# Small Pool memsets interleaved with the indirect row gathers, using a new scratch tensor

A Trainium2 kernel in raw Bass, reviewed for correctness before it was run.

## The reference

~~~python
import numpy as np
import jax
import jax.numpy as jnp
def _softmax(x, axis=-1):
    return jax.nn.softmax(x, axis=axis)
def _gelu(x):
    return jax.nn.gelu(x, approximate=True)
def _silu(x):
    return jax.nn.silu(x)
def _sigmoid(x):
    return jax.nn.sigmoid(x)
def _layernorm(x, axis=-1, eps=1e-05):
    m = jnp.mean(x, axis=axis, keepdims=True)
    v = jnp.var(x, axis=axis, keepdims=True)
    return (x - m) / jnp.sqrt(v + eps)
def _scatter_add(tgt, idx, src, axis=0):
    return tgt.at[idx].add(src)
def _segment_sum(src, seg, n):
    return jax.ops.segment_sum(src, seg, n)
kernel_name = 'mk_gnn_preln_d2_gnn_r8_4cfd62'
def setup_inputs(seed: int=0):
    np.random.seed(seed)
    _w = jnp.asarray
    def _rec_inputs():
        import jax
        import jax.numpy as jnp
        _gk = jax.random.key(seed)
        x = -0.0003713 + 1 * jax.random.normal(jax.random.fold_in(_gk, 1), (6250, 128), jnp.float32)
        src = jax.random.randint(jax.random.fold_in(_gk, 2), (200000,), 0, 6250, jnp.int32)
        dst = jnp.minimum((6250 * jax.random.uniform(jax.random.fold_in(_gk, 3), (200000,)) ** 2.0).astype(jnp.int32), 49999)
        _o = jnp.argsort(dst, stable=True)
        src = src[_o]
        dst = dst[_o]
        edge_attr_64 = 0.000102155 + 1.00015 * jax.random.normal(jax.random.fold_in(_gk, 11), (200000, 64), jnp.float32)
        edge_weight = jax.random.uniform(jax.random.fold_in(_gk, 13), (200000,), jnp.float32, 0.0, 0.999999)
        return (x, src, dst, edge_attr_64, edge_weight)
    x, src, dst, edge_attr_64, edge_weight = _rec_inputs()
    def _L0_gnn_setup():
        import jax, jax.numpy as jnp
        import numpy as np
        N_NODES = 12500
        N_EDGES = 62500
        IN_CH = 128
        EDGE_CH = 64
        def _glorot(key, shape):
            fan_in, fan_out = (shape[0], shape[1])
            lim = (6.0 / (fan_in + fan_out)) ** 0.5
            return jax.random.uniform(key, shape, jnp.float32, -lim, lim)
        key = jax.random.key(seed)
        ks = jax.random.split(key, 14)
        x = jax.random.normal(ks[0], (N_NODES, IN_CH), jnp.float32)
        edge_index = jax.random.randint(ks[1], (2, N_EDGES), 0, N_NODES, jnp.int64)
        edge_attr = jax.random.normal(ks[2], (N_EDGES, EDGE_CH), jnp.float32)
        timestamps = jax.random.uniform(ks[3], (N_EDGES,), jnp.float32)
        We1 = _glorot(ks[4], (EDGE_CH, 2 * EDGE_CH))
        be1 = jnp.zeros((2 * EDGE_CH,), jnp.float32)
        We2 = _glorot(ks[5], (2 * EDGE_CH, IN_CH))
        be2 = jnp.zeros((IN_CH,), jnp.float32)
        Wt = _glorot(ks[6], (1, IN_CH))
        bt = jnp.zeros((IN_CH,), jnp.float32)
        Wn1 = _glorot(ks[7], (2 * IN_CH, IN_CH))
        bn1 = jnp.zeros((IN_CH,), jnp.float32)
        Wn2 = _glorot(ks[8], (IN_CH, IN_CH))
        bn2 = jnp.zeros((IN_CH,), jnp.float32)
        return {'x': x, 'edge_index': edge_index, 'edge_attr': edge_attr, 'timestamps': timestamps, 'We1': We1, 'be1': be1, 'We2': We2, 'be2': be2, 'Wt': Wt, 'bt': bt, 'Wn1': Wn1, 'bn1': bn1, 'Wn2': Wn2, 'bn2': bn2}
    _L0_gnn_all = _L0_gnn_setup()
    _L0_gnn_in = {k: v for k, v in _L0_gnn_all.items() if k in ('We1', 'be1', 'We2', 'be2', 'Wt', 'bt', 'Wn1', 'bn1', 'Wn2', 'bn2')}
    del _L0_gnn_all
    def _L1_gnn_setup():
        import jax, jax.numpy as jnp
        import numpy as np
        N_NODES = 6250
        key = jax.random.key(seed)
        ks = jax.random.split(key, 5)
        d_in, d_out = (128, 128)
        x = jax.random.normal(ks[0], (N_NODES, d_in), dtype=jnp.float32)
        edge_index = jax.random.randint(ks[1], (2, 100000), 0, N_NODES, dtype=jnp.int64)
        W1 = jax.random.normal(ks[2], (d_in, d_out), dtype=jnp.float32) * (1.0 / np.sqrt(d_in))
        b1 = jnp.zeros((d_out,), dtype=jnp.float32)
        W2 = jax.random.normal(ks[3], (d_out, d_out), dtype=jnp.float32) * (1.0 / np.sqrt(d_out))
        b2 = jnp.zeros((d_out,), dtype=jnp.float32)
        return {'x': x, 'edge_index': edge_index, 'W1': W1, 'b1': b1, 'W2': W2, 'b2': b2}
    _L1_gnn_all = _L1_gnn_setup()
    _L1_gnn_in = {k: v for k, v in _L1_gnn_all.items() if k in ('W1', 'b1', 'W2', 'b2')}
    del _L1_gnn_all
    return {'x': x, 'src': src, 'dst': dst, 'edge_attr_64': edge_attr_64, 'edge_weight': edge_weight, 'L0_gnn_We1': _L0_gnn_in['We1'], 'L0_gnn_be1': _L0_gnn_in['be1'], 'L0_gnn_We2': _L0_gnn_in['We2'], 'L0_gnn_be2': _L0_gnn_in['be2'], 'L0_gnn_Wt': _L0_gnn_in['Wt'], 'L0_gnn_bt': _L0_gnn_in['bt'], 'L0_gnn_Wn1': _L0_gnn_in['Wn1'], 'L0_gnn_bn1': _L0_gnn_in['bn1'], 'L0_gnn_Wn2': _L0_gnn_in['Wn2'], 'L0_gnn_bn2': _L0_gnn_in['bn2'], 'L1_gnn_W1': _L1_gnn_in['W1'], 'L1_gnn_b1': _L1_gnn_in['b1'], 'L1_gnn_W2': _L1_gnn_in['W2'], 'L1_gnn_b2': _L1_gnn_in['b2']}
def reference(x, src, dst, edge_attr_64, edge_weight, L0_gnn_We1, L0_gnn_be1, L0_gnn_We2, L0_gnn_be2, L0_gnn_Wt, L0_gnn_bt, L0_gnn_Wn1, L0_gnn_bn1, L0_gnn_Wn2, L0_gnn_bn2, L1_gnn_W1, L1_gnn_b1, L1_gnn_W2, L1_gnn_b2):
    import jax
    import jax.numpy as jnp
    def _L0_gnn_ref(x, edge_index, edge_attr, timestamps, We1, be1, We2, be2, Wt, bt, Wn1, bn1, Wn2, bn2):
        import jax, jax.numpy as jnp
        import numpy as np
        N_NODES = 12500
        N_EDGES = 62500
        IN_CH = 128
        EDGE_CH = 64
        def _glorot(key, shape):
            fan_in, fan_out = (shape[0], shape[1])
            lim = (6.0 / (fan_in + fan_out)) ** 0.5
            return jax.random.uniform(key, shape, jnp.float32, -lim, lim)
        ts = timestamps[:, None]
        ef = jax.nn.relu(edge_attr @ We1 + be1) @ We2 + be2
        tw = jax.nn.sigmoid(ts @ Wt + bt)
        ef = ef * tw
        row, col = (edge_index[0], edge_index[1])
        combined = jnp.concatenate([x[row], ef], axis=1)
        msg = jax.nn.relu(combined @ Wn1 + bn1) @ Wn2 + bn2
        out = jax.ops.segment_sum(msg, col, num_segments=x.shape[0])
        return out + x
    def _L1_gnn_ref(x, edge_index, W1, b1, W2, b2):
        import jax, jax.numpy as jnp
        import numpy as np
        N_NODES = 6250
        src, dst = (edge_index[0], edge_index[1])
        agg = jax.ops.segment_sum(x[src], dst, num_segments=x.shape[0])
        h = x + agg
        h = jax.nn.relu(h @ W1 + b1)
        h = h @ W2 + b2
        return jax.nn.relu(h)
    edge_index = jnp.stack([src, dst])
    h = jnp.maximum(_layernorm(x, axis=-1), 0.0)
    x = x + _L0_gnn_ref(h, edge_index, edge_attr_64, edge_weight, L0_gnn_We1, L0_gnn_be1, L0_gnn_We2, L0_gnn_be2, L0_gnn_Wt, L0_gnn_bt, L0_gnn_Wn1, L0_gnn_bn1, L0_gnn_Wn2, L0_gnn_bn2)
    h = jnp.maximum(_layernorm(x, axis=-1), 0.0)
    x = x + _L1_gnn_ref(h, edge_index, L1_gnn_W1, L1_gnn_b1, L1_gnn_W2, L1_gnn_b2)
    return x
_drawn_inputs = setup_inputs
def setup_inputs(seed=0):
    import zlib
    import numpy as np
    out = dict(_drawn_inputs(seed))
    spreads = {'L0_gnn_be1': (0.0, 0.1),
     'L0_gnn_be2': (0.0, 0.1),
     'L0_gnn_bt': (0.0, 0.65),
     'L0_gnn_bn1': (0.0, 0.1),
     'L0_gnn_bn2': (0.0, 0.1),
     'L1_gnn_b1': (0.0, 2.0),
     'L1_gnn_b2': (0.0, 2.0)}
    factors = {'edge_weight': 45.774, 'L0_gnn_Wt': 7.198}
    for name, (base, spread) in spreads.items():
        noise = np.random.default_rng([zlib.crc32(name.encode()), seed]).standard_normal(out[name].shape)
        drawn = base * np.exp(spread * noise) if base else spread * noise
        out[name] = jnp.asarray(drawn.astype(out[name].dtype))
    for name, factor in factors.items():
        out[name] = (out[name] * factor).astype(out[name].dtype)
    return out
~~~

## The kernel before

This version passed the check below.

Parts that the change does not touch are left out, as marked.

~~~python
from contextlib import ExitStack
import concourse.bass as bass
from concourse import mybir
F32 = mybir.dt.float32
F32R = mybir.dt.float32r
BF16 = mybir.dt.bfloat16
F16 = mybir.dt.float16
I32 = mybir.dt.int32
ALU = mybir.AluOpType
ACT = mybir.ActivationFunctionType
AX = mybir.AxisListType
P = 128
D = 128
K_EDGE = 64
N_NODES = 6250
N_EDGES = 200000
EPS = 1e-5
NT = -(-N_NODES // P)
GT = 7
NG = NT // GT
N_PAD = NT * P
assert NG * GT == NT
TB = 4
BLK = TB * P
RING = 4
NPAIR = -(-N_EDGES // (2 * BLK * RING)) * RING
NBODY = NPAIR // RING
NB = 2 * NPAIR
NTILE = NB * TB
E_PAD = NTILE * P
W_LOG2 = 6
W = 1 << W_LOG2
ACC = N_PAD + W
NBP = 98
NBJ = NB // NBP
assert NBP * NBJ == NB
MAX_SWEEPS = N_PAD // W + 1
FULL_TILES = N_EDGES // P
TAIL = N_EDGES % P
assert TAIL in (0, 32, 64, 96)
CW = 10
TP = NT + NT % 2
CK = CW * TP
VTS = (8, 8, 6, 6, 6, 4, 4, 4, 4, 4, 4, 4)
VT = max(VTS)
VH = VT // 2
CB = 12
NCB = 19
SLOT = CB // RING
NWIN = CB * NCB
NH = NWIN // 2
C_NODES = NWIN * CW
assert CB % RING == 0 and NCB % 2 == 1 and CK <= 512 and NWIN % 2 == 0 and NH <= P and NCB < NBODY
ROUND = 1.5 * 2.0 ** 23
VISIT = 2048
MAX_VISITS = -(-NTILE // min(VTS))
assert len(VTS) == CB and all(v % 2 == 0 for v in VTS) and NTILE < VISIT and VISIT * (NTILE + 1) < 2 ** 24
NP3 = 3
def gnn_program(nc, x, ea, ew, src, src_tiles, dst_tiles, dst_blocks, We1, be1, We2, be2, Wt, bt, Wn1, bn1, Wn2, bn2,
                W1, b1, W2, b2, out):
    ctx = ExitStack()
    with ctx:
        def sb(name, shape, dt=F32):
            return ctx.enter_context(nc.sbuf_tensor(name, shape, dt))
        def sem(name):
            return ctx.enter_context(nc.semaphore(name))
        def dram(name, shape, dt=F32):
            return nc.dram_tensor(name, shape, dt, kind="Internal").ap()
        table0 = dram("table0", (N_PAD, D))
        table1 = dram("table1", (N_PAD, NP3 * D), BF16)
        base_d = dram("base_d", (NB,), I32)
        great_d = dram("great_d", (NB,), I32)
        tleast_d = dram("tleast_d", (NTILE,), I32)
        tgreat_d = dram("tgreat_d", (NTILE,), I32)
        win_d = dram("win_d", (NWIN,), I32)
        xs = sb("xs", [P, NT, D])
        nodes = sb("nodes", [P, NT, D])
        acc = sb("acc", [P, 2, ACC])
        stats = sb("stats", [P, NT, 6])
        mean = sb("mean", [P, NT])
        half = sb("half", [P, NT])
        var = sb("var", [P, NT])
        rstd = sb("rstd", [P, NT])
        count_n = sb("count_n", [P, NT])
        shift = sb("shift", [P, NT])
        we1 = sb("we1", [P, D])
        we2 = sb("we2", [P, D])
        wn1a = sb("wn1a", [P, D])
        wn1b = sb("wn1b", [P, D])
        wn2 = sb("wn2", [P, D])
        w1 = sb("w1", [P, D])
        w2 = sb("w2", [P, D])
        cols = sb("cols", [P, 5])
        be1_c, be2_c, bt_c, b1_c, wt_c = (cols[:, i:i + 1] for i in range(5))
        bn1_r = sb("bn1_r", [P, D])
        bn2_r = sb("bn2_r", [P, D])
        b2_r = sb("b2_r", [P, D])
        ones = sb("ones", [P, 1], F32R)
        iota_s = sb("iota_s", [P, W])
        EC = E_PAD // P
        CROW = CB * CW
        HOT = VT * (P + CK) // 2
        sizes = [EC, RING * BLK, RING * 2 * BLK, 2 * BLK]
        arena = sb("arena", [P, max(sum(sizes) + 2 * BLK, 2 * (NTILE + VT) + NT * CROW + HOT)])
        assert NT * CROW <= ACC and 2 * NTILE <= NT * CROW
        cuts = [sum(sizes[:i]) for i in range(len(sizes) + 1)]
        tile_up, ea_s, tw, hid = (arena[:, a:b] for a, b in zip(cuts, cuts[1:]))
        ea_s = ea_s.rearrange("p (u c) -> p u c", u=RING)
        tw = tw.rearrange("p (u q c) -> p u q c", u=RING, q=2)
        hid = hid.rearrange("p (q c) -> p q c", q=2)
        src_b_all, key_all = (arena[:, i * (NTILE + VT):(i + 1) * (NTILE + VT)] for i in range(2))
        src_b, key = src_b_all[:, 0:NTILE], key_all[:, 0:NTILE]
        at = 2 * (NTILE + VT)
        src_t, rel_add = (arena[:, at + i * NTILE:at + (i + 1) * NTILE] for i in range(2))
        src_i = rel_add.bitcast(I32)
        c_sums = [v.rearrange("p (a n) -> p a n", a=NT) for v in (arena[:, at:at + NT * CROW], acc[:, 1, 0:NT * CROW])]
        at += NT * CROW
        hot_src = arena[:, at:at + VT * P // 2].bitcast(BF16).rearrange("p (t c) -> p t c", t=VT)
        at += VT * P // 2
        hot_key = arena[:, at:at + VT * CK // 2].bitcast(BF16).rearrange("p (t c) -> p t c", t=VT)
        dst_t = sb("dst_t", [P, NTILE], I32)
        least = sb("least", [NBP, NBJ], I32)
        great = sb("great", [NBP, NBJ], I32)
        base_all = sb("base_all", [P, NB], I32)
        base_now = sb("base_now", [1, NB], I32)
        great_all = sb("great_all", [P, NB], I32)
        params = sb("params", [1, 4], I32)
        blk_up = sb("blk_up", [1, NB])
        tleast = sb("tleast", [NBP, NBJ, TB], I32)
        tgreat = sb("tgreat", [NBP, NBJ, TB], I32)
        win_low = sb("win_low", [P, 1])
        win_n = sb("win_n", [P, 5])
        win_i = sb("win_i", [P, 2], I32)
        win_row = sb("win_row", [1, NWIN], I32)
        win_off = sb("win_off", [P, NWIN])
        iota_b = sb("iota_b", [P, P], F16)
        iota_k = sb("iota_k", [P, CK], F16)
        zeros = sb("zeros", [1, CK], BF16)
        rel = sb("rel", [P, NTILE])
        idx = sb("idx", [P, RING, 2 * TB], I32)
        RROW = RING * 2 * TB * D
        big = sb("big", [P, RROW * NP3 // 2])
        assert RROW * NP3 // 2 == RROW + 2 * 2 * TB * D
        rows = big[:, 0:RROW].rearrange("p (u q t d) -> p u q t d", u=RING, q=2, t=TB)
        msg = big[:, RROW:RROW + 2 * 2 * TB * D].rearrange("p (m q t d) -> p m q t d", m=2, q=2, t=TB)
        rows1 = big[:, :].bitcast(BF16).rearrange("p (u q t i d) -> p u q t i d", u=RING, q=2, t=TB, i=NP3)
        parts = big[:, 0:2 * GT * D * NP3 // 2].bitcast(BF16).rearrange("p (s t i d) -> p s t i d", s=2, t=GT, i=NP3)
        left = big[:, GT * D * NP3:GT * D * NP3 + GT * D].rearrange("p (t d) -> p t d", t=GT)
        ef = sb("ef", [P, 2, BLK])
        efs = [ef, arena[:, sum(sizes):sum(sizes) + 2 * BLK].rearrange("p (q c) -> p q c", q=2)]
        assert RING % 2 == 0
        half_at = RROW + 2 * TB * D - GT * D
        stages, stages2 = ([a[:, 0:GT * D].rearrange("p (t d) -> p t d", t=GT) for a in pair] for pair in (
            (big[:, RROW + 2 * TB * D:], big[:, half_at:]),
            (ef[:, :, :].rearrange("p q c -> p (q c)"), big[:, half_at - GT * D:])))
        assert NBJ * BLK + 2 * NB <= half_at - GT * D and GT * D * (NP3 + 1) <= RROW + 2 * TB * D
        dst_b = big[0:NBP, 0:NBJ * BLK].bitcast(I32).rearrange("p (j c) -> p j c", j=NBJ)
        cand_row, span_row = big[0:1, NBJ * BLK:NBJ * BLK + NB], big[0:1, NBJ * BLK + NB:NBJ * BLK + 2 * NB].bitcast(I32)
        nodes_flat = nodes[:, :, :].rearrange("p t d -> p (t d)")
        tleast_all, tgreat_all = (nodes_flat[:, i * NTILE:(i + 1) * NTILE].bitcast(I32) for i in (0, 1))
        meets, firsts = (nodes_flat[:, i * NTILE:(i + 1) * NTILE] for i in (2, 3))
        assert 4 * NTILE <= NT * D and NTILE == EC
        hot = sb("hot", [P, 2, 2, TB, W], F32R)
        hot1 = sb("hot1", [P, 2, TB, W], BF16)
        BANK = 512
        ps = ctx.enter_context(nc.psum_tensor("ps", [P, 8 * BANK], F32))
        p_hid = [ps[:, q * BANK:(q + 1) * BANK] for q in (0, 1)]
        p_iota = ps[:, 2 * BANK:2 * BANK + W]
        p_ef = [ps[:, q * BANK:(q + 1) * BANK] for q in (3, 4)]
        p_pre = [ps[:, q * BANK:(q + 1) * BANK] for q in (5, 6)]
        p_hid2, p_ef2, p_pre2 = (ps[:, q * BANK:(q + 2) * BANK] for q in (0, 3, 5))
        p_agg = ps[:, 7 * BANK:7 * BANK + 4 * W].rearrange("p (q s w) -> p q s w", q=2, s=2)
        p_iota1 = ps[:, 7 * BANK + 4 * W:7 * BANK + 5 * W]
        p_c = [ps[:, q * BANK:q * BANK + CK] for q in (0, 1)]
        p_cs = [ps[:, q * BANK:q * BANK + CROW] for q in (2, 3)]
        p_turn, p_prod = ([ps[:, q * BANK:q * BANK + GT * D].rearrange("p (t d) -> p t d", t=GT) for q in pair]
                          for pair in ((0, 4), (2, 6)))
        ident = sb("ident", [P, P])
        x_loaded = [sem(f"x_loaded{g}") for g in range(NG)]
        params_loaded = sem("params_loaded")
        dst_loaded = sem("dst_loaded")
        dst_tiles_loaded = sem("dst_tiles_loaded")
        consts_made = sem("consts_made")
        base_made = sem("base_made")
        base_stored = sem("base_stored")
        base_loaded = sem("base_loaded")
        sweeps_made = sem("sweeps_made")
        dve_chain = sem("dve_chain")
        var_made = sem("var_made")
        root_made = sem("root_made")
        stats_made = sem("stats_made")
        normed = sem("normed")
        turned = sem("turned")
        stage2_made = sem("stage2_made")
        prod_made = sem("prod_made")
        nodes_made = sem("nodes_made")
        xh_made = sem("xh_made")
        table0_stored = sem("table0_stored")
        table1_stored = [sem(f"table1_stored{s}") for s in (0, 1)]
        ea_loaded = [sem(f"ea_loaded{u}") for u in range(RING)]
        ew_loaded = [sem(f"ew_loaded{u}") for u in range(RING)]
        idx_loaded = [sem(f"idx_loaded{u}") for u in range(RING)]
        gathered = [[sem(f"gathered{u}{q}") for q in (0, 1)] for u in range(RING)]
        hid_mm = sem("hid_mm")
        ef_mm = sem("ef_mm")
        pre_mm = sem("pre_mm")
        pairs_begun = sem("pairs_begun")
        agg_mm = sem("agg_mm")
        tw_made = sem("tw_made")
        hid_made = sem("hid_made")
        ef_made = sem("ef_made")
        pre_made = sem("pre_made")
        msg_made = sem("msg_made")
        acc_added = sem("acc_added")
        hot_made = sem("hot_made")
        rel_made = sem("rel_made")
        rel1_made = sem("rel1_made")
        windows_moved = sem("windows_moved")
        x1_stats = sem("x1_stats")
        out_chain = sem("out_chain")
        acc_staged = sem("acc_staged")
        counts_moved = sem("counts_moved")
        x1_chain = sem("x1_chain")
        acc_zeroed = sem("acc_zeroed")
        upd_mm = sem("upd_mm")
        x1_made = sem("x1_made")
        normed1 = sem("normed1")
        staged1 = sem("staged1")
        turned1 = sem("turned1")
        acc1_made = sem("acc1_made")
        idx1_loaded = [sem(f"idx1_loaded{u}") for u in range(RING)]
        gathered1 = [[sem(f"gathered1{u}{q}") for q in (0, 1)] for u in range(RING)]
        slot1_free = sem("slot1_free")
        hot1_made = sem("hot1_made")
        acc1_added = sem("acc1_added")
        tile_ends_loaded = sem("tile_ends_loaded")
        tile_up_made = sem("tile_up_made")
        win_made = sem("win_made")
        win_stored = sem("win_stored")
        win_loaded = sem("win_loaded")
        src_loaded = sem("src_loaded")
        c_hot = sem("c_hot")
        c_hot_free = sem("c_hot_free")
        c_built = sem("c_built")
        c_moved = sem("c_moved")
        c_done = sem("c_done")
        parts_first = sem("parts_first")
        parts_chain = sem("parts_chain")
        parts_made = sem("parts_made")
        c_added = sem("c_added")
        hid2_mm = sem("hid2_mm")
        hid2_made = sem("hid2_made")
        out_mm = sem("out_mm")
        out_made = sem("out_made")
        out_stored = sem("out_stored")
        N_PARAMS = 16
        block = ctx.enter_context(nc.Block())
        def load_params(engine):
            return (engine.value_load(params[0:1, 0:1], min_val=1, max_val=MAX_SWEEPS),
# ... lines 260 to 262 left out
        def body_at(start, b):
            return nc.s_assert_within(start + b, 0, NBODY - 1,
                                      skip_runtime_bounds_check_because="b ends at NBODY - start")
        def group(ap, g):
            return ap[:, bass.ds(g * GT, GT)]
# ... lines 268 to 271 left out
        def _(sp):
# ... lines 273 to 282 left out
                sp.dma_start(we1[q * K_EDGE:(q + 1) * K_EDGE, :], We1).then_inc(params_loaded, 16)
            with nc.allow_non_contiguous_dma(reason="five columns"):
                for i, b in enumerate((be1, be2, bt, b1, Wt.rearrange("a p -> (a p)"))):
                    sp.dma_start(cols[:, i:i + 1], b.rearrange("(p a) -> p a", a=1)).then_inc(params_loaded, 16)
            for to, b in ((bn1_r, bn1), (bn2_r, bn2), (b2_r, b2)):
                sp.dma_start(to[:, :], b.rearrange("(a d) -> a d", a=1).to_broadcast([P, D])).then_inc(params_loaded, 16)
            sp.wait_ge(base_made, 2)
            sp.dma_start(base_d.rearrange("(p j) -> p j", j=NBJ), least[:, :]).then_inc(base_stored, 16)
            sp.dma_start(great_d.rearrange("(p j) -> p j", j=NBJ), great[:, :]).then_inc(base_stored, 16)
            sp.dma_start(tleast_d.rearrange("(p j) -> p j", p=NBP), tleast[:, :, :].rearrange("p j t -> p (j t)"))\
              .then_inc(base_stored, 16)
            sp.dma_start(tgreat_d.rearrange("(p j) -> p j", p=NBP), tgreat[:, :, :].rearrange("p j t -> p (j t)"))\
              .then_inc(base_stored, 16)
            sp.wait_ge(base_stored, 64)
            one_row = base_d.rearrange("(a n) -> a n", a=1)
            great_one = great_d.rearrange("(a n) -> a n", a=1)
            sp.dma_start(great_all[:, :], great_one.to_broadcast([P, NB])).then_inc(base_loaded, 16)
            sp.dma_start(base_all[:, :], one_row.to_broadcast([P, NB])).then_inc(base_loaded, 16)
            sp.wait_ge(sweeps_made, 1)
            sweeps, start, total, bodies = load_params(sp)
            t0 = table0.rearrange("(p t) d -> p t d", t=NT)
            with sp.Fori(0, NG) as g:
                sp.wait_ge(nodes_made, g + 1)
                sp.dma_start(t0[:, bass.ds(g * GT, GT), :], nodes[:, bass.ds(g * GT, GT), :]).then_inc(table0_stored, 16)
            sp.wait_ge(table0_stored, 16 * NG)
            for to, of in ((tleast_all, tleast_d), (tgreat_all, tgreat_d)):
                sp.dma_start(to[0:NH, :], of.rearrange("(a n) -> a n", a=1).to_broadcast([NH, NTILE]))\
                  .then_inc(tile_ends_loaded, 16)
            ew_v = ew.rearrange("p c -> (p c)").rearrange("(n c) -> n c", c=2 * BLK)
            def load_pair(at, b, u, first):
                pair = at * RING + u
                if not first:
                    for q in (0, 1):
                        sp.wait_ge(gathered[u][q], b * (16 * TB))
                sp.dma_start(idx[:, u, :], src[bass.ds(pair, 1), :, :].rearrange("a p t -> p (a t)"))\
                  .then_inc(idx_loaded[u], 16)
                if not first:
                    sp.wait_ge(hid_mm, b * (2 * RING) + (2 * u + 2 - 2 * RING))
                sp.dma_start(ea_s[:, u, :], ea[bass.ds(pair, 1), :, :].rearrange("a p c -> p (a c)"))\
                  .then_inc(ea_loaded[u], 16)
                if not first:
                    sp.wait_ge(ef_made, b * (2 * RING) + (2 * u + 2 - 2 * RING))
                sp.dma_start(tw[:, u, :, :].rearrange("p q c -> p (q c)"), ew_v[bass.ds(pair, 1), :].to_broadcast([P, 2 * BLK]))\
                  .then_inc(ew_loaded[u], 16)
            for u in range(RING):
                load_pair(0, 0, u, True)
            with sp.Fori(1, NBODY) as b:
                for u in range(RING):
                    load_pair(b, b, u, False)
            with sp.If(sweeps > 1):
                with sp.Fori(1, sweeps) as s:
                    with sp.Fori(0, NBODY) as b:
                        for u in range(RING):
                            load_pair(b, s * NBODY + b, u, False)
            sp.wait_ge(win_made, 2)
            for h in (0, 1):
                sp.dma_start(win_d[h * NH:(h + 1) * NH].rearrange("(p a) -> p a", a=1), win_i[0:NH, h:h + 1])\
                  .then_inc(win_stored, 16)
            sp.wait_ge(win_stored, 32)
            sp.dma_start(win_row[:, :], win_d.rearrange("(a n) -> a n", a=1)).then_inc(win_loaded, 16)
            sp.wait_ge(acc_added, sweeps * NB)
            sp.dma_start(count_n[:, :], acc[0:1, 1, 0:N_PAD].rearrange("a (p t) -> a p t", t=NT)).then_inc(counts_moved, 16)
            sp.dma_start(src_i, src_tiles).then_inc(src_loaded, 16)
            t1 = table1.rearrange("(p t) d -> p t d", t=NT)
            for g in range(NG):
                sp.wait_ge(parts_made, g + 1)
                sp.dma_start(t1[:, g * GT:(g + 1) * GT, :], parts[:, g % 2].rearrange("p t i d -> p t (i d)"))\
                  .then_inc(table1_stored[g % 2], 16)
            def load_indices(b, u, done):
                if done is None:
                    sp.wait_ge(slot1_free, u + 1)
                else:
                    for q in (0, 1):
                        sp.wait_ge(gathered1[u][q], done * (16 * TB))
                pair = body_at(start, b) * RING + u
                sp.dma_start(idx[:, u, :], src[bass.ds(pair, 1), :, :].rearrange("a p t -> p (a t)"))\
                  .then_inc(idx1_loaded[u], 16)
            for u in range(RING):
                load_indices(0, u, None)
            with sp.Fori(1, bodies) as b:
                for u in range(RING):
                    load_indices(b, u, b)
            with sp.If(sweeps > 1):
                body = sp.alloc_register("body")
                sp.reg_mov(body, bodies)
                with sp.Fori(1, sweeps) as s:
                    with sp.Fori(0, bodies) as b:
                        done = sp.snap(body, min_val=1, max_val=MAX_SWEEPS * NBODY)
                        for u in range(RING):
                            load_indices(b, u, done)
                        sp.reg_add(body, body, 1)
            ov = out.rearrange("p (t d) -> p t d", d=D)
            with sp.Fori(0, NG) as g:
                sp.wait_ge(out_made, g + 1)
                sp.dma_start(ov[:, bass.ds(g * GT, GT), :], xs[:, bass.ds(g * GT, GT), :]).then_inc(out_stored, 16)
            sp.wait_ge(out_stored, 16 * NG)
        @block.gpsimd
        def _(pool):
            pool.memset(ident[:, :], 0.0).then_inc(consts_made, 1)
            pool.memset(ones[:, :].bitcast(F32), 1.0).then_inc(consts_made, 1)
            pool.iota(iota_s[:, :], pattern=[[1, W]], base=0, channel_multiplier=0,
                      allow_small_or_imprecise_dtypes=True).then_inc(consts_made, 1)
            for to, pattern, base, step in ((iota_b, [[1, P]], 0, 0), (iota_k, [[1, CK]], 0, 0),
                                            (blk_up, [[1, NB]], 1, 0),
                                            (win_low, [[0, 1]], 0, CW), (win_off, [[CK, NWIN]], 0, 0)):
                pool.iota(to[:, :], pattern=pattern, base=base, channel_multiplier=step,
                          allow_small_or_imprecise_dtypes=True).then_inc(consts_made, 1)
            pool.memset(zeros[:, :], 0.0).then_inc(consts_made, 1)
            pool.wait_ge(consts_made, 9)
            pool.affine_select(out=ident[:, :], in_=ident[:, :], compare_op=ALU.not_equal, fill=1.0,
                               base=0, pattern=[[-1, P]], channel_multiplier=1).then_inc(consts_made, 1)
            pool.iota(tile_up, pattern=[[1, NTILE]], base=1, channel_multiplier=0,
                      allow_small_or_imprecise_dtypes=True).then_inc(tile_up_made, 1)
            pool.memset(acc[:, :, :], 0.0).then_inc(acc_zeroed, 1)
            pool.wait_ge(sweeps_made, 1)
            sweeps, start, total, bodies = load_params(pool)
            def gather_pair(table, to, u, landed):
                for q in (0, 1):
                    for t in range(TB):
                        at = q * TB + t
                        pool.indirect_dma_start(
                            to(u, q, t), None, table,
                            bass.IndirectOffsetOnAxis(ap=idx[:, u, at:at + 1], axis=0))\
                            .then_inc(landed[u][q], 16)
            def to_rows(u, q, t):
                return rows[:, u, q, t, :]
            def to_rows1(u, q, t):
                return rows1[:, u, q, t].rearrange("p i d -> p (i d)")
            pool.wait_ge(table0_stored, 16 * NG)
            for u in range(RING):
                pool.wait_ge(idx_loaded[u], 16)
                gather_pair(table0, to_rows, u, gathered)
            with pool.Fori(1, sweeps * NBODY) as b:
                for u in range(RING):
                    pool.wait_ge(pre_made, b * (2 * RING) + (2 * u + 2 - 2 * RING))
                    pool.wait_ge(idx_loaded[u], b * 16 + 16)
                    pool.wait_ge(agg_mm, b * RING + (u - 1))
                    pool.sem_inc(pairs_begun, 1)
                    gather_pair(table0, to_rows, u, gathered)
            for g in range(NG):
                pool.wait_ge(normed1, g + 1)
                if g >= 2:
                    pool.wait_ge(turned1, g - 1)
                pool.tensor_copy((stages2[0], stages[0])[g % 2], nodes[:, g * GT:(g + 1) * GT, :]).then_inc(staged1, 1)
            for s in (0, 1):
                pool.wait_ge(table1_stored[s], 16 * ((NG + 1 - s) // 2))
            with pool.Fori(0, total) as b:
                for u in range(RING):
                    pool.wait_ge(slot1_free, b * RING + u + 1)
                    pool.wait_ge(idx1_loaded[u], b * 16 + 16)
                    pool.sem_inc(pairs_begun, 1)
                    gather_pair(table1, to_rows1, u, gathered1)
        @block.scalar
        def _(act):
            def root(which):
                act.wait_ge(var_made, which)
                act.activation(var[:, :], var[:, :], ACT.Sqrt).then_inc(root_made, 1)
            root(1)
            act.wait_ge(stats_made, 1)
            for g in range(NG):
                if g >= 2:
                    act.wait_ge(turned, g - 1)
                    act.wait_ge(xh_made, g - 1)
                for t in range(g * GT, (g + 1) * GT):
                    i = act.activation(stages[g % 2][:, t - g * GT, :], xs[:, t, :], ACT.Relu,
                                       bias=shift[:, t:t + 1], scale=rstd[:, t:t + 1])
                i.then_inc(normed, 1)
            act.wait_ge(sweeps_made, 1)
            sweeps, start, total, bodies = load_params(act)
            def hidden(n, first):
                act.wait_ge(hid_mm, n + 2)
                if not first:
                    act.wait_ge(ef_mm, n)
                act.activation(hid[:, :, :].rearrange("p q c -> p (q c)"), p_hid2, ACT.Relu, bias=be1_c).then_inc(hid_made, 2)
            def weight(b, u):
                act.wait_ge(ew_loaded[u], b * 16 + 16)
                v = tw[:, u, :, :].rearrange("p q c -> p (q c)")
                act.activation(v, v, ACT.Sigmoid, bias=bt_c, scale=wt_c).then_inc(tw_made, 2)
            def message(n, m):
                act.wait_ge(pre_made, n + 2)
                v = msg[:, m, :, :, :].rearrange("p q t d -> p (q t d)")
                act.activation(v, v, ACT.Relu).then_inc(msg_made, 2)
            def pair_step(b, u, since):
                n = b * (2 * RING) + 2 * u
                hidden(n, since == 0)
                weight(b, u)
                if since >= 2:
                    message(n - 4, u % 2)
            act.wait_ge(params_loaded, 16 * N_PARAMS)
            with act.Fori(0, sweeps) as s:
                for u in range(RING):
                    pair_step(s * NBODY, u, u)
                with act.Fori(1, NBODY) as b:
                    for u in range(RING):
                        pair_step(s * NBODY + b, u, RING)
                message(s * NB + (NB - 4), 0)
                message(s * NB + (NB - 2), 1)
            act.wait_ge(acc_added, sweeps * NB)
            for g in range(NG):
                if g >= 2:
                    act.wait_ge(upd_mm, g - 1)
                act.activation(stages[g % 2], acc_group(g), ACT.Copy).then_inc(acc_staged, 1)
            root(2)
            act.wait_ge(stats_made, 2)
            for g in range(NG):
                for u in range(GT):
                    t = g * GT + u
                    i = act.activation(nodes[:, t, :],
                                       xs[:, t, :], ACT.Relu,
                                       bias=shift[:, t:t + 1], scale=rstd[:, t:t + 1])
                i.then_inc(normed1, 1)
                act.wait_ge(normed1, g + 1)
                if g >= 2:
                    act.wait_ge(table1_stored[g % 2], 16 * (g // 2))
                act.activation(parts[:, g % 2, :, 0, :], nodes[:, g * GT:(g + 1) * GT, :], ACT.Copy).then_inc(parts_first, 1)
            def move_windows(k, half):
                for i in range(CB):
                    act.wait_ge(c_built, k * CB + i + 1)
                    act.activation(c_sums[half].rearrange("p a (i n) -> p i n a", i=CB)[:, i, :, :],
                                   p_c[i % 2].rearrange("p (n a) -> p n a", a=TP)[:, :, 0:NT], ACT.Copy).then_inc(c_moved, 1)
            act.wait_ge(counts_moved, 16)
            move_windows(0, 0)
            with act.Fori(0, (NCB - 1) // 2) as kk:
                for j in (0, 1):
                    k = kk * 2 + (1 + j)
                    act.wait_ge(c_done, k)
                    move_windows(k, (1 + j) % 2)
            for g in range(NG):
                act.wait_ge(hid2_mm, g + 1)
                if g >= 2:
                    act.wait_ge(out_mm, g - 1)
                act.activation(stages[g % 2], p_turn[g % 2], ACT.Relu, bias=b1_c).then_inc(hid2_made, 1)
        @block.tensor
        def _(pe):
            pe.wait_ge(consts_made, 10)
            pe.wait_ge(params_loaded, 16 * N_PARAMS)
            for g in range(NG + 1):
                if g < NG:
                    pe.wait_ge(normed, g + 1)
                    if g >= 2:
                        pe.wait_ge(stage2_made, g - 1)
# ... lines 524 to 544 left out
            def edge_products(n, first):
                for q in (0, 1):
                    if q == 0:
                        pe.wait_ge(hid_made, n + 2)
                    if not first and q == 0:
                        pe.wait_ge(ef_made, n)
                    pe.matmul(p_ef[q], we2[:, :], hid[:, q, :], start=True, stop=True).then_inc(ef_mm, 1)
# ... lines 552 to 611 left out
            def sum_rows(b, u):
                n = b * (2 * RING) + 2 * u
                pe.wait_ge(hot1_made, n + 2)
                for q in (0, 1):
                    pe.wait_ge(gathered1[u][q], b * (16 * TB) + 16 * TB)
                    for t in range(TB):
                        for p in range(NP3):
                            i = pe.matmul(p_agg[:, q, 0, :], rows1[:, u, q, t, p, :], hot1[:, q, t, :],
                                          start=(t == 0 and p == 0), stop=(t == TB - 1 and p == NP3 - 1))
                i.then_inc(slot1_free, 1)
            seen = pe.alloc_register("seen")
# ... lines 623 to 651 left out
            def batch(k, half, first):
                for i in range(CB):
                    if i % SLOT == 0:
                        sum_rows(k, i // SLOT)
                    count_window(k, i)
                    if i < CB - 1 and not first:
                        row_sums(k, 1 - half, i)
            batch(0, 0, True)
# ... lines 660 to 685 left out
        def _(dve):
# ... lines 687 to 786 left out
            def one_hot(to, iota, b, u, q):
                at = b * (RING * 2 * TB) + (2 * u + q) * TB
                r = rel[:, bass.ds(at, TB)].rearrange("p (t a) -> p t a", a=1).to_broadcast([P, TB, W])
                return dve.tensor_tensor(to[:, q, :, :], iota, r, ALU.is_equal)
            dve.wait_ge(dst_tiles_loaded, 16)
# ... lines 792 to 796 left out
            def add_sums(total, blk, pairs):
                starts = [window_base(blk + q) for q in (0, 1)]
                dve.wait_ge(agg_mm, pairs)
                for q, at in enumerate(starts):
                    to = acc[:, :, bass.ds(at, W)]
                    dve.wait_ge(acc_added, total + q)
                    dve.tensor_tensor(to, p_agg[:, q, :, :], to, ALU.add).then_inc(acc_added, 1)
            def messages(n, s, b, u):
# ... lines 805 to 807 left out
                dve.tensor_tensor(msg[:, u % 2, :, :, :].rearrange("p q t d -> p (q t d)"), p_pre2,
                                  rows[:, u, :, :, :].rearrange("p q t d -> p (q t d)"), ALU.add).then_inc(pre_made, 2)
                at = b * (RING * 2 * TB) + 2 * u * TB
                r = rel[:, bass.ds(at, 2 * TB)].rearrange("p (t a) -> p t a", a=1).to_broadcast([P, 2 * TB, W])
                dve.tensor_tensor(hot[:, u % 2, :, :, :].rearrange("p q t w -> p (q t) w"), iota_t, r, ALU.is_equal)\
                   .then_inc(hot_made, 2)
# ... lines 814 to 854 left out
            def sweep(s, entries):
                for u in range(RING):
                    pair_step(s, 0, u, u)
                    if entries and u % 2:
                        window_entries(u // 2)
                with dve.Fori(1, NBODY) as b:
# ... lines 861 to 912 left out
            def add_sums1(starts, batches, total, pairs):
                dve.wait_ge(c_added, batches)
                dve.wait_ge(slot1_free, pairs + RING)
                for q, at in enumerate(starts):
                    to = acc[:, 0, bass.ds(at, W)]
                    dve.wait_ge(acc1_added, total + q)
                    dve.tensor_tensor(to, p_agg[:, q, 0, :], to, ALU.add).then_inc(acc1_added, 1)
# ... lines 920 to 957 left out
            def window_hots(entry, i):
                win, first, visits = entry
                with dve.Fori(0, visits) as v:
                    at = nc.s_assert_within(first + v * VTS[i], 0, NTILE - 1,
                                            skip_runtime_bounds_check_because="the last visit begins at a tile")
                    made = dve.snap(seen, min_val=0, max_val=NWIN * MAX_VISITS * 2)
                    n = VTS[i] // 2
                    for h in (0, 1):
                        dve.wait_ge(c_hot_free, made + (h + 1))
                        half_src = src_b_all[:, h * n:NTILE + VT][:, bass.ds(at, n)].rearrange("p (t a) -> p t a", a=1)
                        dve.tensor_tensor(hot_src[:, h * VH:h * VH + n, :], iota_v.to_broadcast([P, n, P]),
                                          half_src.to_broadcast([P, n, P]), ALU.is_equal)
                        for t in range(n):
                            m = dve.tensor_scalar(hot_key[:, h * VH + t, :], iota_k[:, :], win_off[:, bass.ds(win, 1)],
                                                  key_all[:, h * n + t:NTILE + VT][:, bass.ds(at, 1)],
                                                  ALU.add, ALU.is_equal)
                        m.then_inc(c_hot, 1)
# ... lines 975 to 984 left out
            def batch(k, half, first):
                at = body_at(start, k)
                entry = window_entry(k, 0)
                for i in range(CB):
                    u = i // SLOT
                    if i % SLOT == 0:
                        pair_hots(at, u)
                        starts = pair_bases(at, u)
                    window_hots(entry, i)
                    if i < CB - 1:
# ... lines 995 to 1031 left out
def kernel(x, src, dst, edge_attr_64, edge_weight, **w):
# ... lines 1033 to 1056 left out
    args = {k: nc.dram_tensor(f"in_{k}", a.shape, mybir.dt.from_np(a.dtype), kind="ExternalInput").ap()
            for k, a in arrays.items()}
    out = nc.dram_tensor("out", (P, NT * D), F32, kind="ExternalOutput").ap()
# ... lines 1060 to 1063 left out
~~~

## The change

The Pool engine issues eight indirect gathers per pair of blocks, and they follow each other with no pause. The change breaks this run up by placing a tiny memset before the third, fifth and seventh gather. Each memset writes a private scratch row, `breath`, which nothing reads, so only Pool's issue pattern changes. Both the float32 layer-0 gathers and the bfloat16 layer-1 gathers use the same helper and get the same spacing.

~~~diff
--- before.py
+++ after.py
@@ -135,8 +135,9 @@
         win_off = sb("win_off", [P, NWIN])
         iota_b = sb("iota_b", [P, P], F16)
         iota_k = sb("iota_k", [P, CK], F16)
         zeros = sb("zeros", [1, CK], BF16)
+        breath = sb("breath", [1, 8])
         rel = sb("rel", [P, NTILE])
         idx = sb("idx", [P, RING, 2 * TB], I32)
         RROW = RING * 2 * TB * D
         big = sb("big", [P, RROW * NP3 // 2])
@@ -399,8 +400,10 @@
             def gather_pair(table, to, u, landed):
                 for q in (0, 1):
                     for t in range(TB):
                         at = q * TB + t
+                        if at and at % 2 == 0:
+                            pool.memset(breath[:, :], 0.0)
                         pool.indirect_dma_start(
                             to(u, q, t), None, table,
                             bass.IndirectOffsetOnAxis(ap=idx[:, u, at:at + 1], axis=0))\
                             .then_inc(landed[u][q], 16)
~~~

## The check

The check is the build for the chip, then a run in the instruction-level simulator with its race detector on. The run must end, and the outputs must be finite and agree with the reference within bounds. The ways it can end:

A. it passes
B. a data race: two accesses to the same memory (SBUF, PSUM or DRAM) that nothing orders, a PSUM bank conflict among them
C. a semaphore race: a wait that different increments can meet, or an increment or clear that is not ordered with a wait and can change what the wait sees
D. deadlock or hang: instructions wait on each other for ever, whether the build finds the cycle, the simulator stops, or the run times out
E. NaN or inf turns up in an output or on the way
F. wrong values: finite, but they differ from the reference by more than the check allows
G. a read of memory that was never written or still holds another tile's data, or an access out of bounds
H. the build refuses the kernel: no space, an operand or instruction that the hardware rules do not allow, or a check of the builder such as low-precision accumulation
I. the chip stops the program with an error

## The review, before the run

**What is new.** There is one allocation, `breath = sb("breath", [1, 8])`. There is one instruction, `pool.memset(breath[:, :], 0.0)`, issued when `at and at % 2 == 0`. With `at = q * TB + t` and `TB = 4`, it runs at 2, 4 and 6, so three times per `gather_pair`. The helper is called in the layer-0 prologue, in the loop over `sweeps * NBODY` and in the loop over `total`.

**Space.**
- The constants give NT = 49, NTILE = 1568, NB = 392 and NWIN = 228.
- The large tensors, in 4-byte words per partition, are `xs` and `nodes` 6272 each, `acc` 12672, `arena` 11544 (its second alternative wins over 9760), `big` 6144, `dst_t` and `rel` 1568 each, and `ef` and `hot` 1024 each.
- All declared tensors, with `breath`, come to about 53,090 words, or 212,360 bytes.
- Rounding each tensor to 32 bytes adds about 408 bytes, giving 212,768.
- The Trainium skill's SBUF page leaves about 208 KiB, or 212,992 bytes, after the descriptor scratch. About 224 bytes remain.
- This is tight, and any constants the builder reserves also count, but `breath` costs only 32 bytes.

**Layout.** Tensors declared after `breath` may move by 32 bytes. That preserves the alignment of `rel`, `idx`, `big` and the bitcast views. Those views are cut from their own tensors, so no overlap changes.

**Semaphores.**
- The memset has no `then_inc`, so no count changes. `gathered[u][q]` still gains 4 × 16 = 64 per trip, matching `b * (16 * TB)` in SP and `(s * NBODY + b) * (16 * TB) + 16 * TB` in VectorE.
- In the two loops `pairs_begun` still gains one per pair, before the first gather.
- The waits on `pre_made`, `idx_loaded`, `agg_mm` and `slot1_free` all precede `gather_pair`. The memset neither moves them nor comes before the first gather.

**Deadlock.** A memset waits on nothing and holds no slot. Pool only reaches later gathers slightly later, and no other engine waits on the memset. The three extra instructions per pair are bounded work in both dynamic loops.

**Gather buffers.** `rows`, `rows1` and `idx` keep their existing ordering. SP still reloads `idx[:, u, :]` only after `gathered[u][q]` or `gathered1[u][q]`. Each DMA still reads its own column `idx[:, u, at:at + 1]`.

**Legality and numerics.**
- Pool may write SBUF, and a float32 memset of `[1, 8]` is ordinary.
- `breath` is never read, so there is no uninitialised read and no value reaches the output.
- A brief contention for the SBUF port shared with VectorE affects time only.

**Least trustworthy place.** Successive memsets write the same 32 bytes with no semaphore between them, first at `at = 2, 4, 6` and then on every trip. The loop waits concern other engines and DMAs, so none proves that the previous memset completed. This is a same-engine write after write.

The kernel orders its visible same-engine read-after-write cases. Examples are `pool.wait_ge(consts_made, 9)` before `affine_select`, and `dve.wait_ge(acc_added, total + q)`. It shows no non-PE example of a bare repeated write, so a strict detector could object here.

Against that, the Trainium skill's GPSIMD page gives partitions 0–15 to one Q7 core, and its hazard is a read of partitions that a different core wrote. `breath` occupies partition 0 only, so one core performs every write in program order. The stored value is always zero and there is no reader. On PE, `sum_rows` already issues twelve matmuls into one `p_agg` region without a wait, relying on in-order issue.

Program order is therefore expected to be accepted for this write after write. It remains the one suspicion that the code itself does not settle.

**Chances.** A 67%, B 24%, C 1%, D 2%, E 0.5%, F 0.5%, G 1%, H 3.5%, I 0.5%.

Forecast: A

## The result

The version failed with a data race.

~~~text
RaceCondition: Single-core race (core 0)
WRITE(breath) without proper synchronization with prior op WRITE(breath) which is Pool instruction #20, but this WRITE is only synchronized with Pool instructions through #15.
Prior Instruction I-588 :  PL Memset out=[dt.float32@breath_set:[[8, 1], [1, 8]]] mode=Const constant=0 
Current Instruction I-595 :  PL Memset out=[dt.float32@breath_set:[[8, 1], [1, 8]]] mode=Const constant=0 
~~~

## The repair

A later version passed the same check. Against the failing version:

~~~diff
--- before.py
+++ after.py
@@ -200,18 +200,19 @@
         table1_stored = [sem(f"table1_stored{s}") for s in (0, 1)]
         ea_loaded = [sem(f"ea_loaded{u}") for u in range(RING)]
         ew_loaded = [sem(f"ew_loaded{u}") for u in range(RING)]
         idx_loaded = [sem(f"idx_loaded{u}") for u in range(RING)]
         gathered = [[sem(f"gathered{u}{q}") for q in (0, 1)] for u in range(RING)]
         hid_mm = sem("hid_mm")
         ef_mm = sem("ef_mm")
         pre_mm = sem("pre_mm")
         pairs_begun = sem("pairs_begun")
+        breathed = sem("breathed")
         agg_mm = sem("agg_mm")
         tw_made = sem("tw_made")
         hid_made = sem("hid_made")
         ef_made = sem("ef_made")
         pre_made = sem("pre_made")
         msg_made = sem("msg_made")
         acc_added = sem("acc_added")
         hot_made = sem("hot_made")
         rel_made = sem("rel_made")
@@ -391,43 +392,47 @@
             pool.memset(zeros[:, :], 0.0).then_inc(consts_made, 1)
             pool.wait_ge(consts_made, 9)
             pool.affine_select(out=ident[:, :], in_=ident[:, :], compare_op=ALU.not_equal, fill=1.0,
                                base=0, pattern=[[-1, P]], channel_multiplier=1).then_inc(consts_made, 1)
             pool.iota(tile_up, pattern=[[1, NTILE]], base=1, channel_multiplier=0,
                       allow_small_or_imprecise_dtypes=True).then_inc(tile_up_made, 1)
             pool.memset(acc[:, :, :], 0.0).then_inc(acc_zeroed, 1)
             pool.wait_ge(sweeps_made, 1)
             sweeps, start, total, bodies = load_params(pool)
-            def gather_pair(table, to, u, landed):
+            def breathe(done, first):
+                if not first:
+                    pool.wait_ge(breathed, done)
+                pool.memset(breath[:, :], 0.0).then_inc(breathed, 1)
+            def gather_pair(table, to, u, landed, pairs=None, first=False):
                 for q in (0, 1):
                     for t in range(TB):
                         at = q * TB + t
-                        if at and at % 2 == 0:
-                            pool.memset(breath[:, :], 0.0)
+                        if pairs is not None and at and at % 2 == 0:
+                            breathe(pairs * (TB - 1) + (at // 2 - 1), first and at == 2)
                         pool.indirect_dma_start(
                             to(u, q, t), None, table,
                             bass.IndirectOffsetOnAxis(ap=idx[:, u, at:at + 1], axis=0))\
                             .then_inc(landed[u][q], 16)
             def to_rows(u, q, t):
                 return rows[:, u, q, t, :]
             def to_rows1(u, q, t):
                 return rows1[:, u, q, t].rearrange("p i d -> p (i d)")
             pool.wait_ge(table0_stored, 16 * NG)
             for u in range(RING):
                 pool.wait_ge(idx_loaded[u], 16)
-                gather_pair(table0, to_rows, u, gathered)
+                gather_pair(table0, to_rows, u, gathered, u, u == 0)
             with pool.Fori(1, sweeps * NBODY) as b:
                 for u in range(RING):
                     pool.wait_ge(pre_made, b * (2 * RING) + (2 * u + 2 - 2 * RING))
                     pool.wait_ge(idx_loaded[u], b * 16 + 16)
                     pool.wait_ge(agg_mm, b * RING + (u - 1))
                     pool.sem_inc(pairs_begun, 1)
-                    gather_pair(table0, to_rows, u, gathered)
+                    gather_pair(table0, to_rows, u, gathered, b * RING + u)
             for g in range(NG):
                 pool.wait_ge(normed1, g + 1)
                 if g >= 2:
                     pool.wait_ge(turned1, g - 1)
                 pool.tensor_copy((stages2[0], stages[0])[g % 2], nodes[:, g * GT:(g + 1) * GT, :]).then_inc(staged1, 1)
             for s in (0, 1):
                 pool.wait_ge(table1_stored[s], 16 * ((NG + 1 - s) // 2))
             with pool.Fori(0, total) as b:
                 for u in range(RING):
~~~

## Which parts matter

Each of these was run through the same check:

- only the part of the repair at lines 209 to 209 (from `agg_mm = sem("agg_mm")`) of the failing version: failed with a data race, as before
- the repair without its part at lines 404 to 405 (from `if at and at % 2 == 0:`) of the failing version: failed with a data race, as before
- the repair without its part at lines 417 to 417 (from `gather_pair(table0, to_rows, u, gathered)`) of the failing version: deadlocked ("DeadlockException: Deadlock detected! / simulate(): machine quiescent with 38 timeline(s) still parked — deadlock: /   core 0 I-1208: parked on SemWait { wait: SyncWait { sync_type: semaphore, id: 157, ant_name: Some("pre_made"), wait_mode: sem_ge_reg, wait_value: None, wait_reg: Some("Activation_tmp_1177") }, receive_overhead_ns: 4 }")
- the repair without its part at lines 424 to 424 (from `gather_pair(table0, to_rows, u, gathered)`) of the failing version: passed the check

## Why

**The fault.** The lines at fault are `if at and at % 2 == 0:` and `pool.memset(breath[:, :], 0.0)`. Each `gather_pair` call runs this memset three times, at `at` = 2, 4 and 6. Every call writes the same eight words of partition 0. The memset has no `then_inc`, so no semaphore of its own records that it finished. Nothing later can wait on it directly, and the next memset starts with no proof that the last one ended.

The tool's message says exactly this. Two Pool memsets both have `out=[dt.float32@breath_set:[[8, 1], [1, 8]]]`. The earlier one is "Pool instruction #20". The later one is "only synchronized with Pool instructions through #15". Some wait therefore ordered the later memset after Pool's older work, but none reached #20. Pool's program order did not count. That the value is always zero, and that nothing reads `breath`, did not count either.

**The repair.** It adds the semaphore `breathed` and the helper `breathe`. Each memset now ends in `.then_inc(breathed, 1)`. Every memset except the very first is preceded by `pool.wait_ge(breathed, done)`.

The value `pairs * (TB - 1) + (at // 2 - 1)` is the number of memsets issued before this one:
- Pair 0 gives 0 (its wait is skipped by `first`), then 1, then 2.
- Pair 1 begins at 3.
- The four prologue pairs issue 12 in all.
- The loop's first pair is `b * RING + u` = 4, and it begins at 12.

Each write is thus ordered after the completion of the one before. In layer 0 this is a cure, not a way of hiding the race from the checker. Layer 1 is different: its call passes no `pairs`, so its memsets are simply gone. A version with ordered memsets there as well was not run.

**What the part runs decide.**
- The declaration alone changes nothing; it failed with a data race, as before.
- With the part at lines 404 to 405 left out, the bare memset stays and the race stays.
- Without the part at line 417, the prologue issues no memset. Pool then enters the loop, and at pair 4, `at` = 2, it waits for `breathed` to reach 12 while the count is 0. The 12 increments expected earlier in Pool's code were never issued. All remaining increments lie behind that wait in the same stream, so Pool waits for itself. The parked `pre_made` wait in the printed line, whose register is named for Activation, fits an effect downstream: Pool has stopped issuing gathers, and `pre_made` comes from the add that reads the gathered rows. The waits that would complete that chain are in lines left out. The prologue arguments are thus bookkeeping that the loop's count needs.
- Without the part at line 424, the check passed. The loop then has no memset, and the prologue's 12 stay ordered. The loop argument is not needed to remove the race; it keeps the spacing in the layer-0 loop.

**Not settled.** The message does not say which trip the two memsets belong to. It does not say which wait gave the order through #15. Whether a `breath` row per memset would also have passed was not run.

## On a chip

Probably only the checker objects. Every write puts the same zeros into partition 0, and no code reads `breath`, so the order of the writes cannot change any result; the Trainium skill's GPSIMD page gives that partition to one Q7 core, and the hazard it describes is a read of partitions that another core wrote. No run on a chip is shown.

## The review in hindsight

The review named the cause under "Least trustworthy place" and then chose another letter. It saw that no wait "proves that the previous memset completed" and that this is "a same-engine write after write".

The step that went wrong is "On PE, `sum_rows` already issues twelve matmuls into one `p_agg` region without a wait", followed by "Program order is therefore expected to be accepted for this write after write." Matmuls of one accumulation group on PE were taken as evidence for plain Pool writes, and nothing in the printed code supported carrying that over.

The review's own remark, "It shows no non-PE example of a bare repeated write", was the better evidence. Printed code such as `dve.wait_ge(acc_added, total + q)` before each add into `acc` orders an engine after its own earlier write. The same GPSIMD page also says that an instruction's completion gates those who wait on its semaphore and does not hold back the next Pool instruction. Here the memset with no semaphore, repeated onto one address, gave the next one nothing to wait for. Harmlessness of the data was weighed where only order mattered.

The failing version was not refused for space. The printed race says nothing against the semaphore counts or the deadlock finding, but it does not test them either.

## What to carry to other kernels

When a change adds a repeated write to a scratch buffer, check that a wait or an explicit drain orders each write after the completion of the one before, even on one non-PE engine with constant data and no reader. Program order on Pool did not satisfy the race detector here, and in-order accumulation on PE is no precedent for it. When such a running count is added, every call that the count assumes must really increment it, or a later wait may never end.
